# A change to a kernel

A Trainium2 kernel in Tile. Each change is traced through the code before it is run; then its result is given, and at the end why.

## The inputs

The reference program's inputs, by name, type and shape:

~~~text
x: float32 [625, 512]
src: int32 [20625]
dst: int32 [20625]
edge_type_2: int32 [20625]
L0_gnn_basis1: float32 [30, 512, 512]
L0_gnn_att1: float32 [2, 30]
L0_gnn_gate_w1: float32 [2, 512, 1]
L0_gnn_root1: float32 [512, 512]
L0_gnn_bias1: float32 [512]
L0_gnn_basis2: float32 [30, 512, 512]
L0_gnn_att2: float32 [2, 30]
L0_gnn_gate_w2: float32 [2, 512, 1]
L0_gnn_root2: float32 [512, 512]
L0_gnn_bias2: float32 [512]
L0_mix_W_qkv: float32 [512, 1536]
L0_mix_W_out: float32 [512, 512]
L0_mix_b_out: float32 [512]
L0_ffn_Wr: float32 [512, 8]
L0_ffn_br: float32 [8]
L0_ffn_W1: float32 [8, 512, 512]
L0_ffn_b1: float32 [8, 512]
L0_ffn_W2: float32 [8, 512, 512]
L0_ffn_b2: float32 [8, 512]
L1_gnn_W1: float32 [512, 128]
L1_gnn_b1: float32 [128]
L1_gnn_a1s: float32 [128]
L1_gnn_a1d: float32 [128]
L1_gnn_Wsk1: float32 [512, 128]
L1_gnn_bsk1: float32 [128]
L1_gnn_g1: float32 [128]
L1_gnn_be1: float32 [128]
L1_gnn_Wh1: float32 [16, 128, 512]
L1_gnn_bh1: float32 [16, 512]
L1_gnn_Wh2: float32 [16, 512, 128]
L1_gnn_bh2: float32 [16, 128]
L1_gnn_Wsk2: float32 [128, 1024]
L1_gnn_bsk2: float32 [1024]
L1_gnn_W2: float32 [128, 1024]
L1_gnn_b2: float32 [1024]
L1_gnn_a2s: float32 [1024]
L1_gnn_a2d: float32 [1024]
L1_gnn_g2: float32 [1024]
L1_gnn_be2: float32 [1024]
L1_gnn_Wsk3: float32 [1024, 512]
L1_gnn_bsk3: float32 [512]
L1_gnn_W3: float32 [1024, 512]
L1_gnn_b3: float32 [512]
L1_gnn_a3s: float32 [512]
L1_gnn_a3d: float32 [512]
L1_gnn_g3: float32 [512]
L1_gnn_be3: float32 [512]
L1_mix_Wq: float32 [512, 512]
L1_mix_Wkv: float32 [1024, 512]
L1_ffn_Wg: float32 [512, 8]
L1_ffn_W1: float32 [8, 512, 128]
L1_ffn_b1: float32 [8, 128]
L1_ffn_W2: float32 [8, 128, 512]
L1_ffn_b2: float32 [8, 512]
~~~

## The kernel

This version passes the check below. Parts that the changes do not touch are left out, as marked.

~~~python
from contextlib import ExitStack
import concourse.bass as bass
import concourse.tile as tile
from concourse import mybir
# ... lines 5 to 10 stand in the diff
AF = mybir.ActivationFunctionType
OP = mybir.AluOpType
AX = mybir.AxisListType
PSUM = bass.MemoryType.PSUM
N = 625
P = 125
NT = 5
D = 512
KD = 4
NE = 165
# ... lines 21 to 26 stand in the diff
NEAR = 2
SURE = 2
BANK = 512
NEG_BIG = -1.0e30
def cols(t):
    return slice(t * P, (t + 1) * P)
def ks(k):
    return slice(k * 128, (k + 1) * 128)
@with_exitstack
def kernel_body(ctx: ExitStack, tc: tile.TileContext, A, out: bass.AP):
    nc = tc.nc
    const = ctx.enter_context(tc.tile_pool(name="const", bufs=1))
    w8 = ctx.enter_context(tc.tile_pool(name="w8", bufs=4, side="right"))
    small = ctx.enter_context(tc.tile_pool(name="small", bufs=3))
    x = const.tile([P, NT, D], F32, name="x")
# ... lines 42 to 49 stand in the diff
    nc.gpsimd.memset(eps5, 1e-5)
    ones = const.tile([P, 1], F32, name="ones")
    nc.gpsimd.memset(ones, 1.0)
    turn = [0]
    scalar_only = [True]
    def evac(dst, src):
        turn[0] += 1
        if scalar_only[0] or turn[0] % 2:
            nc.scalar.copy(dst, src)
        else:
            nc.vector.tensor_copy(dst, src)
    def load_w(src, name="w"):
        k = src.shape[0] // 128
        t = w8.tile([128, k, src.shape[1]], F32, tag="w", name=name)
        nc.sync.dma_start(t, src.rearrange("(k p) m -> p k m", p=128))
        return t
# ... lines 66 to 69 left out
    def load_row(pool, src, name, p=P):
# ... lines 71 to 78 left out
    def layernorm(src, width, dst, g=None, be=None, leaky=False, tiles=range(NT)):
        for t in tiles:
            n = (width + BANK - 1) // BANK
            w = width // n
            st = small.tile([P, n, 6], F32, name="ln_st")
            for i in range(n):
                nc.vector.bn_stats(st[:, i, :], src(t)[:, i * w:(i + 1) * w])
            mv = small.tile([P, 2], F32, name="ln_mv")
            nc.vector.bn_aggr(mv, st)
            sd = small.tile([P, 1], F32, name="ln_sd")
            nc.scalar.activation(sd, mv[:, 1:2], AF.Sqrt, bias=eps5[:P])
            rs = small.tile([P, 1], F32, name="ln_rs")
            nc.vector.reciprocal(rs, sd)
            d = dst(t)
            if g is None:
                nc.vector.tensor_scalar(d, src(t), mv[:, 0:1], rs, op0=OP.subtract, op1=OP.mult)
            else:
                nc.vector.scalar_tensor_tensor(d, src(t), mv[:, 0:1], g, op0=OP.subtract, op1=OP.mult)
                nc.vector.scalar_tensor_tensor(d, d, rs, be, op0=OP.mult, op1=OP.add)
            if leaky:
                nc.vector.scalar_tensor_tensor(d, d, 0.2, d, op0=OP.mult, op1=OP.max)
    def transpose_rows(psum, src, dst, t, k0=0):
        n = src.shape[1] // 128
        pt = psum.tile([128, n, 128], F32, name="ps1")
        for k in range(n):
            nc.tensor.transpose(pt[:, k, :P], src[:, ks(k)], ident[:P, :P])
        evac(dst[:, k0:k0 + n, cols(t)], pt[:, :, :P])
    def mm_nodes(ps, pairs):
        m = pairs[0][0].shape[1]
        for lo, hi in ((0, BANK), (BANK, N)):
            for i, (l, r) in enumerate(pairs):
                nc.tensor.matmul(ps[:m, lo:hi], l, r[:, lo:hi], start=(i == 0),
                                 stop=(i == len(pairs) - 1))
    def mm(ps, pairs):
        for i, (l, r) in enumerate(pairs):
            nc.tensor.matmul(ps, l, r, start=(i == 0), stop=(i == len(pairs) - 1))
# ... lines 115 to 121 left out
    wpool = esrc.enter_context(tc.tile_pool(name="wmix", bufs=1))
    keep = esrc.enter_context(tc.tile_pool(name="keepA", bufs=2))
    featA = esrc.enter_context(tc.tile_pool(name="featA", bufs=1))
    basis_pool = esrc.enter_context(tc.tile_pool(name="basis", bufs=3))
    stage_pool = esrc.enter_context(tc.tile_pool(name="stage", bufs=2))
    rowsA = esrc.enter_context(tc.tile_pool(name="rowsA", bufs=1))
    adj = ExitStack()
    epool = adj.enter_context(tc.tile_pool(name="edges", bufs=1))
    ohp = adj.enter_context(tc.tile_pool(name="onehot", bufs=9))
    dec = adj.enter_context(tc.tile_pool(name="decode", bufs=1))
    aps = adj.enter_context(tc.tile_pool(name="adj_ps", bufs=1, space=PSUM))
    early2 = adj.enter_context(tc.tile_pool(name="ps2a", bufs=1, space=PSUM))
    early1 = adj.enter_context(tc.tile_pool(name="ps1a", bufs=2, space=PSUM))
    mps = adj.enter_context(tc.tile_pool(name="mix_ps", bufs=2, space=PSUM))
    banks = [early2, early1, lambda: mps.tile([128, D], F32, name="mix")]
    def two_banks():
        return banks[0].tile([128, 2 * BANK], F32, name="ps2")
    def one_bank():
        return banks[1].tile([128, BANK], F32, name="ps1")
    def mix_bank():
        return banks[2]()
    edges_i = epool.tile([P, 3, NE], I32, name="edges_i")
    for i, n in enumerate(("dst", "src", "edge_type_2")):
        for p in (slice(0, 112), slice(112, P)):
# ... lines 146 to 153 stand in the diff
    edges = epool.tile([P, 2, NE], F32, name="edges")
    nc.vector.tensor_copy(edges, edges_i[:, 0:2, :])
    iota_i = dec.tile([P, NW], I32, tag="vf", name="iota_i")
    nc.gpsimd.iota(iota_i, pattern=[[1, NW]], base=0, channel_multiplier=0)
    iota = epool.tile([P, NW], F16, name="iota")
    nc.vector.tensor_copy(iota, iota_i)
    def node_field():
        prod = epool.tile([P, NE], I32, name="prod")
        nc.vector.tensor_scalar(prod, edges_i[:, 1, :], 8389.0, None, op0=OP.mult)
# ... lines 163 to 165 left out
        nc.vector.scalar_tensor_tensor(d, tq, -float(P), edges[:, 1, :], op0=OP.mult, op1=OP.add)
        r2 = epool.tile([P, NE], F32, tag="prod", name="r2")
        nc.vector.tensor_scalar(r2, edges_i[:, 2, :], 0.0, 2.0, op0=OP.not_equal, op1=OP.mult)
# ... lines 169 to 175 left out
    main0 = aps.tile([128, BANK], F32, name="main")
    tail0 = aps.tile([128, NW - BANK], F32, name="tail")
    def count_group(g):
# ... lines 179 to 182 left out
        for c in range(c0, c0 + ODG):
            os_ = ohp.tile([P, NW], BF, name="os")
            nc.vector.tensor_scalar(os_, iota, edges[:, 0, c:c + 1], wfield[:, c:c + 1],
                                    op0=OP.is_equal, op1=OP.mult)
            nc.tensor.matmul(main0, od[:, c - c0, :], os_[:, :BANK], start=c == 0, stop=c == NE - 1)
            nc.tensor.matmul(tail0, od[:, c - c0, :], os_[:, BANK:], start=c == 0, stop=c == NE - 1)
    def decode_fields(main, tail):
        vf = dec.tile([P, NW], F32, name="vf")
        nc.scalar.copy(vf[:, :BANK], main[:P])
        nc.scalar.copy(vf[:, BANK:], tail[:P])
        mx = dec.tile([P, 2], F32, name="vmax")
        nc.vector.tensor_reduce(mx[:, 0:1], vf, AX.X, OP.max)
        nc.vector.tensor_scalar(mx[:, 1:2], mx[:, 0:1], float(4 ** 10), 1.0e6, op0=OP.is_ge, op1=OP.mult)
        vi = dec.tile([P, NW], I32, name="vi")
        nc.vector.tensor_scalar(vi, vf, float(2 ** 24 - 1), None, op0=OP.min)
        sums = dec.tile([P, 11], F32, name="sums")
# ... lines 199 to 206 stand in the diff
        return tot
    def not_counts(tot):
        ps = one_bank()
        nc.tensor.matmul(ps[:1, :1], ones, tot, start=True, stop=True)
# ... lines 211 to 219 stand in the diff
                nc.sync.dma_start(some[:, i:i + 1], A[n].rearrange("(p c) -> p c", p=P)[:, bass.ds(c, 1)])
            ends = dec.tile([P, 3 + NT], F32, name="some_f")
            nc.vector.tensor_copy(ends[:, 0:1], some[:, 0:1])
            nc.vector.tensor_scalar(ends[:, 2:3], some[:, 2:3], 0.0, None, op0=OP.not_equal)
            nc.vector.tensor_scalar(ends[:, 1:2], some[:, 2:3], 0.0, None, op0=OP.is_equal)
            for t in range(NT):
                nc.vector.tensor_scalar(ends[:, 3 + t:4 + t], some[:, 1:2], -float(t * P), None, op0=OP.add)
            os_ = [ohp.tile([P, NW], BF, name="os") for _ in range(2)]
            for r in range(2):
                nc.vector.tensor_scalar(os_[r], iota, ends[:, 0:1], ends[:, 1 + r:2 + r],
                                        op0=OP.is_equal, op1=OP.mult)
# ... lines 231 to 279 stand in the diff
        return pool.tile([128, KD, N], F32, tag="a", name=name)
    def ones_column(v):
        return v.rearrange("p (a b) -> p a b", b=129)
    def key_value_sums(kvb, kphi, v, p):
        ps = one_bank()
        mm(ps[:, :129], [(kphi[:, t, ks(p)], v[:, t, 129 * p:129 * p + 129]) for t in range(NT)])
# ... lines 286 to 289 left out
    def mixed_values(r, z, qT, kvb, t, times=None):
        ps = two_banks()
        for p in range(4):
            c = BANK * (p // 2) + 130 * (p % 2)
            mm(ps[:P, c:c + 130], [(qT[:, p, cols(t)], kvb[:, p, :])])
        o = ps[:P].rearrange("p (b c) -> p b c", c=BANK)[:, :, :260].rearrange("p b (i c) -> p b i c", c=130)
# ... lines 296 to 309 left out
    def key(t):
        ps = one_bank()
        mm(ps[:P], [(xnT[:, k, cols(t)], wk[:, k, :]) for k in range(KD)])
        feature_map(ps[:P], kphi[:, t, :D], dec, P, tag="part", bufs=3)
    def value(t):
        ps = one_bank()
        mm(ps[:P], [(xnT[:, k, cols(t)], wv[:, k, :]) for k in range(KD)])
        d = ones_column(v[:, t, :])
        nc.scalar.copy(d[:, :, :128], ps[:P].rearrange("p (a b) -> p a b", b=128))
        nc.gpsimd.memset(d[:, :, 128:129], 1.0)
    def query(m):
        ps = two_banks()
        mm_nodes(ps, [(wq[:, k, ks(m)], xnT[:, k, :]) for k in range(KD)])
        feature_map(ps[:, :N], qT[:, m, :], dec, 128, tag="part", bufs=3)
    pieces = [lambda f=f, t=t: f(t) for f in (key, value) for t in range(NT)]
    pieces += [lambda m=m: query(m) for m in range(KD)]
# ... lines 326 to 332 stand in the diff
        pick = rowsA.tile([NB, 128], F32, name="att_pick")
# ... lines 334 to 347 stand in the diff
        g = rowsA.tile([128, KD, 32], F32, name=f"gwp{i}")
        nc.gpsimd.memset(g, 0.0)
        nc.gpsimd.tensor_copy(g[:, :, 0:2], gw[i].rearrange("p (k r) -> p k r", r=2))
        gwp.append(g)
    strips = rowsA.tile([128, 2], F32, name="strips")
    nc.vector.tensor_reduce(strips, ident.rearrange("p (k c) -> p c k", k=4)[:, 0:2, :], AX.X, OP.add)
    row, part = (stage_pool.tile([128, D], F32, name="stage")[:1] for _ in range(2))
    nc.scalar.dma_start(row, A["L0_gnn_bias1"][None, :])
    bias3 = rowsA.tile([65, D], BF, name="bias3")
    nc.gpsimd.memset(bias3, 0.0)
    ones3 = rowsA.tile([65, P], BF, name="ones3")
    nc.gpsimd.memset(ones3, 1.0)
    for i in (0, 32, 64):
        nc.gpsimd.tensor_copy(bias3[i:i + 1, :], row)
# ... lines 362 to 375 stand in the diff
    for t in range(NT):
        transpose_rows(early1, xn[:, t, :], xnT, t)
# ... lines 378 to 390 stand in the diff
    mix()
# ... lines 392 to 398 stand in the diff
        count_any()
    adj.close()
    ps2 = ctx.enter_context(tc.tile_pool(name="ps2", bufs=2, space=PSUM))
    ps1 = ctx.enter_context(tc.tile_pool(name="ps1", bufs=4, space=PSUM))
    banks[:] = [ps2, ps1, one_bank]
    lpool = ctx.enter_context(tc.tile_pool(name="late", bufs=1, side="right"))
# ... lines 405 to 414 stand in the diff
            nc.tensor.matmul(ps[32 * k:32 * k + 32, :P], gwp[layer - 1][:, k, :], xnT[:, k, cols(t)],
                             start=True, stop=True)
        g = tmpA.tile([128, P], F32, name="gsum", bufs=2)
        nc.scalar.copy(g, ps[:, :P])
        return lambda: mm(psg[:P, 2 * t:2 * t + 2], [(g, strips)])
    def gates_of(psg):
# ... lines 421 to 445 stand in the diff
        late = gate_sums(psg, 1, t)
# ... lines 447 to 453 stand in the diff
    waiting = None
    for t in range(NT):
        r = attn[:, t, :]
        z = small.tile([P, 8], F32, name="z")
        mixed_values(r, z, qT, kvb, t)
# ... lines 459 to 502 stand in the diff
    nc.gpsimd.memset(zero, 0.0)
    for i in range(8 + EXTRA):
        nc.gpsimd.dma_start(xd[128 * i:128 * i + 128, :], zero)
    for i in range(7 + SURE, 8 + EXTRA):
        nc.gpsimd.dma_start(yd[128 * i:128 * i + 128, :], zero)
    def iota_row(width, step, base, name, pool=lpool):
        ti = pool.tile([P, width], I32, name=name + "_i")
        nc.gpsimd.iota(ti, pattern=[[step, width]], base=base, channel_multiplier=0)
# ... lines 511 to 514 left out
    first = iota_row(8, 128, -1, "first")
    blocks = iota_row(EXTRA, 1, 0, "blocks")
    before = lpool.tile([P, P], F32, name="before")
    make_upper_triangular(nc, before, val=1.0, diag=True)
# ... lines 519 to 537 left out
    pick = lpool.tile([P, NT], F32, name="pick")
    def routed(t):
        if t == NT - 1:
            logits.append(one_bank())
        mm(logits[-1][:P, 8 * t:8 * t + 8], [(xnT[:, k, cols(t)], wr[:, 8 * k:8 * k + 8]) for k in range(KD)])
    def chosen(ps, lo, hi):
        n, ts = hi - lo, slice(lo, hi)
        nc.vector.tensor_add(lg[:, ts, :], ps[:P, 8 * lo:8 * hi].rearrange("p (t e) -> p t e", e=8),
                             br[:, None, :].to_broadcast([P, n, 8]))
        nc.vector.tensor_reduce(mx[:, ts], lg[:, ts, :], AX.X, OP.max)
        nc.vector.tensor_tensor(oh[:, ts, :], lg[:, ts, :], mx[:, ts, None].to_broadcast([P, n, 8]), OP.is_equal)
        nc.vector.tensor_mul(oh[:, ts, :], oh[:, ts, :], down[:, None, :].to_broadcast([P, n, 8]))
        nc.vector.tensor_reduce(pick[:, ts], oh[:, ts, :], AX.X, OP.max)
# ... lines 551 to 568 stand in the diff
    routed(NT - 1)
    chosen(logits[1], NT - 1, NT)
    in_order.__exit__(None, None, None)
    esrc.close()
    lpool2 = ctx.enter_context(tc.tile_pool(name="late2", bufs=1, side="right"))
    up = iota_row(128, 1, 1, "up", lpool2)
    row_i = lpool2.tile([128, 1], I32, name="row_i")
    nc.gpsimd.iota(row_i, pattern=[[0, 1]], base=128 * (7 + SURE), channel_multiplier=1)
# ... lines 577 to 589 left out
    def softmax8(pool, ps, bias=None):
# ... lines 591 to 600 left out
        nc.vector.tensor_reduce(sm, lg, AX.X, OP.add)
# ... lines 602 to 604 left out
    def router(pool, wr, bias=None):
        ps = one_bank()
# ... lines 607 to 620 stand in the diff
        nc.vector.scalar_tensor_tensor(junk[:w.shape[0]], w, 1.0, a, op0=OP.mult, op1=OP.mult,
                                       accum_out=dst)
# ... lines 623 to 629 stand in the diff
        ps = one_bank()
        mm(ps[:P, 0:40], [(before, oh.rearrange("p t e -> p (t e)")),
                          (allp, past[:, :NT, :].rearrange("p t e -> p (t e)"))])
        pse = one_bank()
        mm(pse[:P, :8], [(allp, past[:, NT, :])])
# ... lines 635 to 638 left out
        def one_hot(e):
            sel = hp.tile([128, NT, 128], F32, tag="sel", name="sel", bufs=NEAR)[:P]
            nc.vector.tensor_tensor(sel, up[:, None, :].to_broadcast([P, NT, 128]),
                                    rk[:, :, e:e + 1].to_broadcast([P, NT, 128]), OP.is_equal)
            near.append(sel)
# ... lines 644 to 660 left out
        lo = rows.tile([P, NT], F32, name="lo")
        hi = rows.tile([P, NT], F32, name="hi")
# ... lines 663 to 668 left out
        nc.vector.scalar_tensor_tensor(hi, rank, 128.0, hi, op0=OP.is_gt, op1=OP.mult)
        nc.vector.tensor_add(lo, lo, rank)
        slot = rows.tile([P, NT], I32, name="slot")
# ... lines 672 to 674 left out
        def choices():
            done = rows.tile([1, EXTRA, 8], F32, name="done")
# ... lines 677 to 682 left out
            more = rows.tile([1, 1], I32, name="more")
# ... lines 684 to 689 left out
            return eid_i, more, top
        scatters = []
        for t in range(NT):
            sc = nc.gpsimd.indirect_dma_start(
                out=xd, out_offset=bass.IndirectOffsetOnAxis(ap=slot[:, t:t + 1], axis=0),
                in_=xn[:, t, :], in_offset=None)
            for other in scatters:
                tc.declare_no_dep(sc.ins, other.ins, reason="no slot is used twice")
            scatters.append(sc)
        eid_i, more, top = choices()
        def gathered(i):
            t = xgp.tile([128, D], F32, tag="xg", name="xg")
            nc.sync.dma_start(t, xd[128 * i:128 * i + 128, :])
            return t
        def bias_row(i):
            brow = hp.tile([128, D], F32, name="b2row")
# ... lines 706 to 712 stand in the diff
                brow = brows[i] if i in brows else bias_row(i)
                w1, w2 = weights[i] if i < 6 else load_expert(i, i)
                bias = b1[:, 4 * i:4 * i + 4]
            else:
                brow = hp.tile([128, D], F32, name="b2row")
                e = nc.values_load(eid_i[:, i - 8:i - 7], engines=(mybir.EngineType.SP,), min_val=0, max_val=7)
                with tc.high_priority(offset=400):
                    w1, w2 = load_expert(i, e)
                bias = hp.tile([128, 4], F32, name="b1x")
                nc.sync.dma_start(bias, A["L0_ffn_b1"].rearrange("p (e m) -> p e m", m=4)[:, e, :])
                nc.sync.dma_start(brow, A["L0_ffn_b2"][e].partition_broadcast(128))
            xgT = hp.tile([128, KD, 128], F32, name="xgT")
            pt = one_bank().rearrange("p (k q) -> p k q", q=128)
            if i < NEAR:
                for k in range(KD):
                    mm(pt[:, k, :], [(xn[:, t, ks(k)], near[i][:, t, :]) for t in range(NT)])
            else:
                src = xg[i] if i < 8 + SURE else gathered(i)
# ... lines 731 to 752 left out
        def scores():
            w = w8.tile([128, KD, 258], F32, tag="w", name="wl1")
            junk_pool.append(rows)
# ... lines 756 to 760 left out
            wl1.append(w)
        def last_rows():
            sf = rows.tile([P, NT], F32, name="sf")
            nc.vector.tensor_add(sf, lo, hi)
            ps = two_banks().rearrange("p (t q) -> p t q", q=128)
            for t in range(NT):
                nc.tensor.transpose(ps[:, t, :P], sf[:, t:t + 1].to_broadcast([P, 128]), ident[:P, :P])
            sel = hp.tile([128, NT, 128], F32, tag="sel", name="sel_last", bufs=NEAR)[:, :, :P]
            nc.vector.tensor_scalar(sel, ps[:, :NT, :P], last_row, None, op0=OP.is_equal)
            return sel
# ... lines 771 to 778 stand in the diff
            after = block(i)
            rest()
            rest = after
        ye = rest()
        full = nc.values_load(more, min_val=0, max_val=1)
        with tc.If(full > 0):
            for i in range(8 + SURE, 8 + EXTRA):
                block(i)()
        yg = [xgp.tile([128, D], F32, tag="xg", name="yg")[:P] for _ in range(NT)]
        for t in range(NT):
            nc.gpsimd.indirect_dma_start(out=yg[t], out_offset=None, in_=yd,
                                         in_offset=bass.IndirectOffsetOnAxis(ap=slot[:, t:t + 1], axis=0))
        held = []
        for t in range(NT):
            if t % 2 == 0:
                pair = two_banks() if t < NT - 1 else one_bank()
# ... lines 795 to 799 left out
    with ExitStack() as st:
        rows = st.enter_context(tc.tile_pool(name="rowsC", bufs=1))
        gp = st.enter_context(tc.tile_pool(name="gatC", bufs=2))
# ... lines 803 to 806 left out
        def source_row(s):
            ps = two_banks().rearrange("p (t q) -> p t q", q=128)
            for t in range(NT):
                nc.tensor.transpose(ps[:P, t, :P], s[:, t, 0:1].to_broadcast([P, P]), ident[:P, :P])
            sb = gp.tile([P, NT, P], F32, name="s_src", bufs=1)
            nc.scalar.copy(sb, ps[:P, :NT, :P])
            return sb.rearrange("p t q -> p (t q)")
        class Attention:
            def __init__(self, s):
                self.s, self.sb = s, source_row(s)
                self.den = small.tile([P, NT], F32, name="den")
                self.cT = g1p.tile([P, NT, N], F32, name="cT")
                self.w = []
                for t in range(NT):
                    self.tile(t)
                self.rd = small.tile([P, NT], F32, name="rd")
                nc.vector.reciprocal(self.rd, self.den)
            def tile(self, t):
# ... lines 825 to 831 stand in the diff
                leaky(e)
# ... lines 833 to 839 stand in the diff
                for j in range(NT):
                    nc.tensor.transpose(pt[:P, j, :P], w[:, cols(j)], ident[:P, :P])
                evac(self.cT[:, :, cols(t)], pt[:P, :NT, :P])
# ... lines 843 to 847 left out
        kphi = nodes_tile(mp, "kphi1")
        qT = mp.tile([128, KD, N], F32, name="qT1")
        w_ = {}
        def key(t):
            ps = one_bank()
            mm(ps[:P], [(xnT[:, k, cols(t)], w_["k"][:, k, :]) for k in range(KD)])
# ... lines 854 to 875 left out
        in_order = tc.manual_schedule(engines={mybir.EngineType.PE})
        in_order.__enter__()
        with ExitStack() as s1:
            lp = s1.enter_context(tc.tile_pool(name="gat1", bufs=1))
# ... lines 880 to 911 left out
            with tc.manual_schedule(engines={mybir.EngineType.DVE, mybir.EngineType.Activation}):
                for t in range(NT):
                    scaled(t, held[t])
                stats, pts, sums = {0: arrived(0)}, {}, {}
# ... lines 916 to 926 left out
            hp = s1.enter_context(tc.tile_pool(name="heads", bufs=2))
            key(0)
            fillers += [lambda: (key(1), key(2)), lambda: key(3), lambda: key(4), lambda: value(0), lambda: value(1)]
            att = Attention(sc1)
# ... lines 931 to 943 left out
            acc = lp.tile([128, N], F32, name="acc")
# ... lines 945 to 955 left out
            def second_half(h, hm):
                sg = acc if h == 0 else hp.tile([128, N], F32, name="sg")
# ... lines 958 to 980 left out
        with ExitStack() as s2:
            lp = s2.enter_context(tc.tile_pool(name="gat2", bufs=1))
# ... lines 983 to 994 left out
            with tc.tile_pool(name="rows2", bufs=1) as rp:
# ... lines 996 to 1024 left out
                att = Attention(sc2)
# ... lines 1026 to 1032 left out
                def second(t):
                    ps = two_banks()
                    for c in range(2):
                        mm(ps[:P, c * BANK:(c + 1) * BANK],
                           [(aT[:, cols(t)], wl2[:, 0, c * BANK:(c + 1) * BANK])])
                    nc.vector.scalar_tensor_tensor(y2[:, t, :], ps[:P], att.rd[:, t:t + 1], y2[:, t, :],
                                                   op0=OP.mult, op1=OP.add)
                    st6 = small.tile([P, 2, 6], F32, name="ln_st2")
                    for i in range(2):
                        nc.vector.bn_stats(st6[:, i, :], y2[:, t, i * BANK:(i + 1) * BANK])
                    mv = small.tile([P, 2], F32, name="ln_mv")
                    nc.vector.bn_aggr(mv, st6)
                    sd = small.tile([P, 1], F32, name="ln_sd")
                    nc.scalar.activation(sd, mv[:, 1:2], AF.Sqrt, bias=eps5[:P])
                    rs = small.tile([P, 2], F32, name="ln_rs2")
                    nc.vector.reciprocal(rs[:, 0:1], sd)
                    nc.vector.tensor_scalar(rs[:, 1:2], mv[:, 0:1], rs[:, 0:1], -1.0, op0=OP.mult, op1=OP.mult)
                    nc.scalar.activation(y2[:, t, :], y2[:, t, :], AF.Identity, scale=rs[:, 0:1], bias=rs[:, 1:2])
                def columns(t):
                    for c in range(2):
# ... lines 1053 to 1055 left out
                        for k in range(4 * c, 4 * c + 4):
                            nc.scalar.activation(y2T[:, k, cols(t)], pt[:, k % 4, :P], AF.Identity,
                                                 scale=gbT[:, k:k + 1], bias=gbT[:, 8 + k:9 + k])
# ... lines 1059 to 1078 left out
            lp = s2.enter_context(tc.tile_pool(name="gat3", bufs=1))
# ... lines 1080 to 1091 left out
            att = Attention(sc3)
# ... lines 1093 to 1111 left out
    with ExitStack() as st:
        rows = st.enter_context(tc.tile_pool(name="rowsE", bufs=1))
        hp = st.enter_context(tc.tile_pool(name="hD", bufs=2))
# ... lines 1115 to 1152 left out
        ps = one_bank()
# ... lines 1154 to 1156 left out
        first = hidden(0)
# ... lines 1158 to 1168 left out
        def summed(ps, t, es):
            for e in es:
                nc.tensor.matmul(ps[:P], hs[:, e, cols(t)], w2[e // 4][:, e % 4, :], start=e == 0, stop=e == 7)
# ... lines 1172 to 1199 left out
_RENAME = {"L1_mix_Wq": "L1_mix_WqT", "L1_mix_Wkv": "L1_mix_WkvT"}
def kernel(**inputs):
# ... lines 1202 to 1208 left out
    for name, a in inputs.items():
# ... lines 1210 to 1212 left out
        aps[_RENAME.get(name, name)] = nc.dram_tensor(
# ... lines 1214 to 1219 left out
~~~

## The check

Each version is built for the chip and then run in the instruction-level simulator with its race detector on. The run must end, and the outputs must be finite and agree with the reference within bounds. A version can fail by a data race, a semaphore race, a deadlock, NaN or inf, wrong values, a read of memory that it has not written, or a refusal by the build. The simulator fills memory that was never written with NaN and refuses most reads of bytes that still belong to an earlier tile. Tile gives a tile its slot at its first write; tiles of one tag take their slots in the order in which the code first writes them, while other ready work may be reordered; a deadlock over slots is found when the kernel is built. The race detector takes semaphore waits and drains, with what follows from them, as order. Queue order serves between TensorE's matmuls and transposes, except in the row-tile case below; on another engine it does not order a compute instruction's write after an earlier compute instruction's read, whatever the distance. It also counts as data races, when nothing orders them, two engines on one PSUM bank and 32-partition quadrant, reads included; two matmuls from different row tiles of one tiling mode into one bank and quadrant; and two Pool instructions in which different Q7 cores both read or both write the same 16 partitions, the cores being counted from each operand's start partition. A wait on an engine's compute instruction covers its earlier compute instructions. Most reads of SBUF or PSUM bytes last written under another tensor's name are refused, padding included.

## Change 1, to the kernel above

~~~diff
--- before.py
+++ after.py
@@ -5,6 +5,7 @@
 from concourse.masks import make_identity, make_upper_triangular
 from concourse._compat import with_exitstack
 F32 = mybir.dt.float32
+F32R = mybir.dt.float32r
 F16 = mybir.dt.float16
 BF = mybir.dt.bfloat16
 I32 = mybir.dt.int32
@@ -21,6 +22,7 @@
 ODG = 11
 NW = 626
 NB = 30
+PLAN = "PDDPDPDDPDPDDPDDPDP" + 19 * "D"
 BGROUPS = (15, 15)
 BROWS = 8
 EXTRA = 4
@@ -42,8 +44,7 @@
     xv = const.tile([P, NT, 4 * 129], F32, name="xn")
     xn = xv[:, :, :D]
     xnT = const.tile([128, KD, N], F32, name="xnT")
-    cnt0 = const.tile([P, NT, N], F32, name="cnt0")
-    cnt1 = const.tile([P, NT, N], F32, name="cnt1")
+    counts = [[const.tile([P, NW], F32R, tag=f"c{r}{t}", name=f"counts{r}{t}") for t in range(NT)] for r in range(2)]
     ident = const.tile([128, 128], F32, name="ident")
     make_identity(nc, ident)
     eps5 = const.tile([128, 1], F32, name="eps5")
@@ -146,8 +147,9 @@
             nc.sync.dma_start(edges_i[p, (1, 0, 2)[i], :], A[n].rearrange("(p c) -> p c", p=P)[p])
     for p in (slice(0, 112), slice(112, P)):
         nc.scalar.dma_start(x[p], A["x"].rearrange("(t p) o -> p t o", p=P)[p])
-    attT = rowsA.tile([NB, 2], F32, name="attT")
-    nc.sync.dma_start(attT, A["L0_gnn_att1"].rearrange("r b -> b r"))
+    attT = rowsA.tile([NB, 4], F32, name="attT")
+    for i in (1, 2):
+        nc.sync.dma_start(attT[:, 2 * i - 2:2 * i], A[f"L0_gnn_att{i}"].rearrange("r b -> b r"))
     att2 = rowsA.tile([128, 2 * NB], F32, name="att2")
     nc.sync.dma_start(att2, A["L0_gnn_att2"].rearrange("r b -> (r b)").partition_broadcast(128))
     gw = [load_small(rowsA, A[f"L0_gnn_gate_w{i}"], f"gw{i}") for i in (1, 2)]
@@ -199,8 +201,7 @@
         for k in range(10):
             part = dec.tile([P, NW], I32, name="part", bufs=3)
             nc.vector.tensor_scalar(part, vi, 2 * k, 3, op0=OP.arith_shift_right, op1=OP.bitwise_and)
-            nc.scalar.activation((cnt1 if k % 2 else cnt0)[:, k // 2, :], part[:, :N], AF.Copy,
-                                 accum_out=sums[:, k:k + 1])
+            nc.scalar.activation(counts[k % 2][k // 2], part, AF.Copy, accum_out=sums[:, k:k + 1])
         nc.vector.tensor_copy(sums[:, 10:11], mx[:, 1:2])
         tot = dec.tile([P, 1], F32, name="tot")
         nc.vector.tensor_reduce(tot, sums, AX.X, OP.add)
@@ -211,9 +212,14 @@
         flag = const.tile([1, 1], I32, name="flag")
         nc.vector.tensor_scalar(flag, ps[:1, :1], float(P * NE), None, op0=OP.not_equal)
         return flag
+    cexact = tc.dram_tile([2 * NT, P, NW], F32, name="cexact")
+    cover = tc.dram_tile([2 * NT, P, NW], F32, name="cover")
     def count_any():
-        nc.gpsimd.memset(cnt0, 0.0)
-        nc.gpsimd.memset(cnt1, 0.0)
+        held = [w8.tile([128, KD * D], F32, tag="w", name="whole") for _ in range(3)]
+        whole = [held[i // 3][:P, NW * (i % 3):NW * (i % 3) + NW] for i in range(9)]
+        whole.append(dec.tile([P, NW], F32, tag="vf", name="whole9"))
+        for c in whole:
+            nc.gpsimd.memset(c, 0.0)
         with tc.For_i(0, NE, 1) as c:
             some = dec.tile([P, 3], I32, name="some")
             for i, n in enumerate(("src", "dst", "edge_type_2")):
@@ -231,49 +237,62 @@
             for t in range(NT):
                 od = ohp.tile([P, 128], BF, name="od", bufs=1)
                 nc.vector.tensor_scalar(od, iota[:, :128], ends[:, 3 + t:4 + t], None, op0=OP.is_equal)
-                for r, cnt in ((0, cnt0), (1, cnt1)):
+                for r in range(2):
+                    cnt = whole[NT * r + t]
                     main = aps.tile([128, BANK], F32, name="main")
                     tail = aps.tile([128, NW - BANK], F32, name="tail")
                     nc.tensor.matmul(main, od, os_[r][:, :BANK], start=True, stop=True)
                     nc.tensor.matmul(tail, od, os_[r][:, BANK:], start=True, stop=True)
-                    nc.vector.tensor_add(cnt[:, t, :BANK], cnt[:, t, :BANK], main[:P])
-                    nc.vector.tensor_add(cnt[:, t, BANK:], cnt[:, t, BANK:], tail[:P, :N - BANK])
-    def mix_bases_1(wpool):
-        w = wpool.tile([128, 2, KD * D], F32, name="wmix")
-        src = A["L0_gnn_basis1"].rearrange("b (i c) o -> i b c o", c=BROWS)
-        acc = [None]
-        def step(q):
+                    nc.vector.tensor_add(cnt[:, :BANK], cnt[:, :BANK], main[:P])
+                    nc.vector.tensor_add(cnt[:, BANK:], cnt[:, BANK:], tail[:P])
+        for i, c in enumerate(whole):
+            nc.sync.dma_start(cexact[i], c)
+            short = counts[i // NT][i % NT]
+            nc.vector.tensor_copy(short, c)
+            nc.vector.tensor_sub(c, c, short.bitcast(F32))
+            nc.sync.dma_start(cover[i], c)
+    class Bases:
+        def __init__(self, layer, wpool, slices=KD):
+            self.w = wpool and wpool.tile([128, 2, KD * D], F32, name="wmix")
+            self.layer, self.slices, self.acc = layer, slices, None
+        def rows_of(self, q):
             i0, g = 4 * (q // 2), q % 2
             n, b0 = BGROUPS[g], sum(BGROUPS[:g])
-            k = BROWS * n
+            src = A[f"L0_gnn_basis{self.layer}"].rearrange("b (i c) o -> i b c o", c=BROWS)
             bt = basis_pool.tile([128, KD, D], F32, name="basis")
             for j in range(4):
-                nc.sync.dma_start(bt[:k, j, :], src[i0 + j, b0:b0 + n])
+                nc.sync.dma_start(bt[:BROWS * n, j, :], src[i0 + j, b0:b0 + n])
+            return bt
+        def product(self, q, bt):
+            i0, g = 4 * (q // 2), q % 2
+            k = BROWS * BGROUPS[g]
             if g == 0:
-                acc[0] = mix_bank()
+                self.acc = mix_bank()
             for j in range(4):
-                nc.tensor.matmul(acc[0][32 * j:32 * j + 32, :], att1[g][:k], bt[:k, j, :],
+                nc.tensor.matmul(self.acc[32 * j:32 * j + 32, :], atts[self.layer][g][:k], bt[:k, j, :],
                                  start=(g == 0), stop=(g == 1))
             if g == 1:
                 sg = stage_pool.tile([128, D], F32, name="stage")
-                nc.scalar.copy(sg, acc[0])
+                nc.scalar.copy(sg, self.acc)
                 for j in range(4):
                     k, p0 = (i0 + j) // 16, 8 * ((i0 + j) % 16)
-                    nc.gpsimd.dma_start(w[p0:p0 + 8, :, k * D:(k + 1) * D], sg[32 * j:32 * j + 16, :])
-        return w, [lambda q=q: step(q) for q in range(32)]
-    def mix_bases_2(wpool):
-        w = wpool.tile([128, 2, KD * D], F32, name="wmix")
-        for b in range(NB):
+                    nc.gpsimd.dma_start(self.w[p0:p0 + 8, :, k * D:(k + 1) * D], sg[32 * j:32 * j + 16, :])
+        def basis(self, b):
+            n = KD - self.slices
             bt = basis_pool.tile([128, KD, D], F32, name="basis")
-            nc.sync.dma_start(bt, A["L0_gnn_basis2"][b].rearrange("(k p) o -> p k o", p=128))
-            bf = bt.rearrange("p k o -> p (k o)")
+            nc.sync.dma_start(bt[:, :n, :], A[f"L0_gnn_basis{self.layer}"][b, 128 * self.slices:, :]
+                              .rearrange("(k p) o -> p k o", p=128))
+            return bt
+        def add(self, b, bt):
+            n = KD - self.slices
+            bf = bt[:, :n, :].rearrange("p k o -> p (k o)")
             for r in range(2):
                 c = att2[:, r * NB + b:r * NB + b + 1]
+                w = self.w[:, r, self.slices * D:]
                 if b == 0:
-                    nc.vector.tensor_scalar_mul(w[:, r, :], bf, c)
+                    nc.vector.tensor_scalar_mul(w, bf, c)
                 else:
-                    nc.vector.scalar_tensor_tensor(w[:, r, :], bf, c, w[:, r, :], op0=OP.mult, op1=OP.add)
-        return w
+                    nc.vector.scalar_tensor_tensor(w, bf, c, w, op0=OP.mult, op1=OP.add)
     def nodes_tile(pool, name):
         return pool.tile([P, NT, D], F32, tag="a", name=name)
     def feats_tile(pool, name):
@@ -326,7 +345,7 @@
     in_order = tc.manual_schedule(engines={mybir.EngineType.PE})
     in_order.__enter__()
     count_group(0)
-    att1 = []
+    atts = {1: [], 2: []}
     b0 = 0
     for n in BGROUPS:
         k = BROWS * n
@@ -334,14 +353,16 @@
         nc.vector.tensor_copy(pick[:, :k].rearrange("p (b c) -> p b c", b=n),
                               ident[:NB, b0:b0 + n, None].to_broadcast([NB, n, BROWS]))
         ps = one_bank()
-        nc.tensor.matmul(ps[:k, :2], pick[:, :k], attT, start=True, stop=True)
+        nc.tensor.matmul(ps[:k, :4], pick[:, :k], attT, start=True, stop=True)
         mask = rowsA.tile([128, BROWS], F32, name="att_mask", bufs=2)
         nc.vector.tensor_reduce(mask[:k], ident[:k, :k].rearrange("p (b c) -> p c b", b=n), AX.X, OP.add)
-        a = rowsA.tile([128, 32], F32, name=f"att1_{b0}")
-        nc.gpsimd.memset(a, 0.0)
-        for r in range(2):
-            nc.vector.tensor_scalar_mul(a[:k, r:2 * BROWS:2], mask[:k], ps[:k, r:r + 1])
-        att1.append(a)
+        for layer in (1, 2):
+            a = rowsA.tile([128, 32], F32, name=f"att{layer}_{b0}")
+            nc.gpsimd.memset(a, 0.0)
+            for r in range(2):
+                i = 2 * layer - 2 + r
+                nc.vector.tensor_scalar_mul(a[:k, r:2 * BROWS:2], mask[:k], ps[:k, i:i + 1])
+            atts[layer].append(a)
         b0 += n
     gwp = []
     for i in range(2):
@@ -362,14 +383,16 @@
         if i < 64:
             nc.gpsimd.tensor_copy(part, bias3[i:i + 1, :])
             nc.gpsimd.tensor_sub(row, row, part)
-    wm1, steps = mix_bases_1(wpool)
+    first_bases = Bases(1, wpool)
+    wm1 = first_bases.w
+    steps = list(range(8 * KD))
     def mix(n=1):
-        for step in steps[:n]:
-            step()
+        for q in steps[:n]:
+            first_bases.product(q, first_bases.rows_of(q))
         del steps[:n]
     mix()
     count_group(1)
-    mix()
+    mix(2)
     wk = load_w(A["L0_mix_W_qkv"][:, 512:1024], "wk")
     layernorm(lambda t: x[:, t, :], D, lambda t: xn[:, t, :])
     count_group(2)
@@ -378,13 +401,11 @@
     for g in range(2, NE // ODG):
         if g > 2:
             count_group(g)
-        mix(2 if g % 3 == 0 else 1)
+        mix(2)
         if g == 3:
             wv = load_w(A["L0_mix_W_qkv"][:, 1024:1536], "wv")
         if g == 6:
             wq = load_w(A["L0_mix_W_qkv"][:, 0:512], "wq")
-        if g == 9:
-            root = load_w(A["L0_gnn_root1"], "root1")
         for _ in range(0 if g == 2 else 2 if g in (5, 8) else 1):
             pieces.pop(0)()
     tot = decode_fields(main0, tail0)
@@ -392,7 +413,27 @@
     for p in range(4):
         key_value_sums(kvb, kphi, v, p)
         mix(p % 2)
+    assert not steps
     flag = not_counts(tot)
+    second_bases = Bases(2, None, 1)
+    plan = list(PLAN)
+    assert plan.count("P") == 8 and plan.count("D") == NB
+    loaded, done = [], {"P": 0, "D": 0}
+    def load_next():
+        if len(loaded) < len(plan):
+            kind = plan[len(loaded)]
+            i = plan[:len(loaded)].count(kind)
+            loaded.append(second_bases.rows_of(i) if kind == "P" else second_bases.basis(i))
+    def second(kinds):
+        for kind in kinds:
+            n = sum(done.values())
+            assert plan[n] == kind
+            bt, i = loaded[n], done[kind]
+            (second_bases.product if kind == "P" else second_bases.add)(i, bt)
+            done[kind] += 1
+            load_next()
+    for _ in range(3):
+        load_next()
     in_order.__exit__(None, None, None)
     again = nc.values_load(flag, min_val=0, max_val=1)
     with tc.If(again > 0):
@@ -405,10 +446,10 @@
     wpool2 = esrc.enter_context(tc.tile_pool(name="wmix2", bufs=1))
     act = esrc.enter_context(tc.tile_pool(name="actR", bufs=2))
     tmpA = esrc.enter_context(tc.tile_pool(name="tmpR", bufs=1))
-    in_order = tc.manual_schedule(engines={mybir.EngineType.PE})
+    in_order = tc.manual_schedule(engines={mybir.EngineType.PE, mybir.EngineType.DVE, mybir.EngineType.SP})
     in_order.__enter__()
-    root2 = load_w(A["L0_gnn_root2"], "root2")
-    wout = load_w(A["L0_mix_W_out"], "wout")
+    root = load_w(A["L0_gnn_root1"], "root1")
+    second_bases.w = wm2 = wpool2.tile([128, 2, KD * D], F32, name="wmix")
     def gate_sums(psg, layer, t):
         ps = one_bank()
         for k in range(KD):
@@ -421,25 +462,40 @@
         gate = tmpA.tile([P, NT, 2], F32, name="gate")
         nc.scalar.activation(gate.rearrange("p t r -> p (t r)"), psg[:P, :2 * NT], AF.Sigmoid)
         return gate
-    def aggregated(layer, gate, between=lambda: None):
-        yT = []
-        for r, cnt in ((0, cnt0), (1, cnt1)):
-            gx = nodes_tile(act, f"gx{layer}_{r}")
-            for t in range(NT):
-                nc.scalar.activation(gx[:, t, :], xn[:, t, :], AF.Copy, scale=gate[:, t, r:r + 1])
-            y = keep.tile([128, KD, N], F32, tag="a", name=f"yT{layer}_{r}")
-            for m in range(KD):
-                ps = two_banks()
-                mm_nodes(ps, [(gx[:, t, ks(m)], cnt[:, t, :]) for t in range(NT)])
-                evac(y[:, m, :], ps[:, :N])
-                between()
-            yT.append(y)
-        return yT
+    def messages(layer, gate, wm, between=""):
+        parts = [[pool.tile([P, NT, D], F32R, tag="a", name=f"z{layer}{r}{j}") for j in range(2)]
+                 for r, pool in enumerate((keep, act))]
+        between = iter(between.split("|"))
+        for t in range(NT):
+            for r, (hi, lo) in enumerate(parts):
+                ps = one_bank()
+                mm(ps[:P], [(xnT[:, k, cols(t)], wm[:, r, k * D:(k + 1) * D]) for k in range(KD)])
+                g = gate[:, t, r:r + 1]
+                nc.scalar.activation(hi[:, t, :], ps[:P], AF.Copy, scale=g)
+                nc.vector.scalar_tensor_tensor(lo[:, t, :], ps[:P], g, hi[:, t, :].bitcast(F32),
+                                               op0=OP.mult, op1=OP.subtract)
+                second(next(between, ""))
+        return parts
+    def over(parts, open_banks):
+        with tc.If(again > 0):
+            for i in range(2 * NT):
+                r, t = i // NT, i % NT
+                for j, ps in enumerate(open_banks):
+                    c = stage_pool.tile([128, D], F32, tag="stage", name="c")[:P, :P]
+                    nc.sync.dma_start(c, cover[i][:, cols(j)])
+                    cr = stage_pool.tile([128, D], F32R, tag="stage", name="cr")[:P, :P]
+                    nc.vector.tensor_copy(cr, c)
+                    for part in parts[r]:
+                        nc.tensor.matmul(ps[:P], cr, part[:, t, :], start=False, stop=False)
+    def summed(parts, t):
+        return [(cnt[j][:, cols(t)], part[:, j, :]) for cnt, ps in zip(counts, parts)
+                for j in range(NT) for part in ps]
     def dense(ps, pairs, first, last):
         for i, (l, r) in enumerate(pairs):
             nc.tensor.matmul(ps[:P], l, r, start=first and i == 0, stop=last and i == len(pairs) - 1)
-    def relation_pairs(yT, wm, t):
-        return [(yT[r][:, k, cols(t)], wm[:, r, k * D:(k + 1) * D]) for r in range(2) for k in range(KD)]
+    def five_banks():
+        a, b, c = two_banks(), two_banks(), one_bank()
+        return [a[:, :BANK], a[:, BANK:], b[:, :BANK], b[:, BANK:], c]
     psg = one_bank()
     waiting = None
     for t in range(NT):
@@ -447,7 +503,7 @@
         if waiting:
             waiting()
         waiting = late
-    mix()
+    second("P")
     waiting()
     gate = gates_of(psg)
     attn = nodes_tile(act, "attn")
@@ -459,44 +515,50 @@
         if waiting:
             waiting()
         waiting = lambda r=r, t=t: transpose_rows(ps1, r, qT, t)
-        mix()
+        second({0: "D", 2: "D", 4: "P"}.get(t, ""))
     waiting()
     attnT = qT
-    yT1 = aggregated(1, gate, mix)
-    mix(len(steps))
+    root2 = load_w(A["L0_gnn_root2"], "root2")
+    wout = load_w(A["L0_mix_W_out"], "wout")
+    z = messages(1, gate, wm1, "D|P|D|DP|D|PD|D|PD|D|PD")
+    second("P")
     for n in ("L0_gnn_bias2", "L0_mix_b_out"):
         row = stage_pool.tile([128, D], F32, name="stage")
         nc.sync.dma_start(row[:P], A[n].partition_broadcast(P))
         for t in range(NT):
             nc.gpsimd.tensor_add(x[:, t, :], x[:, t, :], row[:P])
-    wm2 = mix_bases_2(wpool2)
     psg = one_bank()
     sums = []
-    for t in range(NT):
-        ps = one_bank()
+    banks5 = five_banks()
+    for ps in banks5:
         dense(ps, [(ones3, bias3)], True, False)
+    over(z, banks5)
+    for t, ps in enumerate(banks5):
         dense(ps, [(xnT[:, k, cols(t)], root[:, k, :]) for k in range(KD)], False, False)
         if t:
             transpose_rows(ps1, xn[:, t - 1, :], xnT, t - 1)
-        dense(ps, relation_pairs(yT1, wm1, t), False, True)
-        with tc.high_priority(offset=400):
-            nc.scalar.activation(xn[:, t, :], ps[:P], AF.Relu)
+        dense(ps, summed(z, t), False, True)
+        nc.scalar.activation(xn[:, t, :], ps[:P], AF.Relu)
         if sums:
             sums.pop()()
         if t:
             sums.append(gate_sums(psg, 2, t - 1))
+        second("DD")
     def own_pairs(t):
         return ([(xnT[:, k, cols(t)], root2[:, k, :]) for k in range(KD)]
                 + [(attnT[:, k, cols(t)], wout[:, k, :]) for k in range(KD)])
-    begun = {0: one_bank()}
-    dense(begun[0], own_pairs(0), True, False)
+    banks5 = five_banks()
+    dense(banks5[0], own_pairs(0), True, False)
     transpose_rows(ps1, xn[:, 4, :], xnT, 4)
-    begun[1] = one_bank()
-    dense(begun[1], own_pairs(1), True, False)
+    second("DD")
+    dense(banks5[1], own_pairs(1), True, False)
     sums.pop()()
     gate_sums(psg, 2, 4)()
     gate = gates_of(psg)
-    yT2 = aggregated(2, gate)
+    for t in range(2, NT):
+        second("DD")
+        dense(banks5[t], own_pairs(t), True, False)
+    second((len(plan) - sum(done.values())) * "D")
     xd = tc.dram_tile([(8 + EXTRA) * 128, D], F32, name="xd")
     yd = tc.dram_tile([(8 + EXTRA) * 128, D], F32, name="yd")
     zero = stage_pool.tile([128, D], F32, name="stage")
@@ -551,18 +613,16 @@
         nc.vector.tensor_tensor(oh[:, ts, :], oh[:, ts, :], pick[:, ts, None].to_broadcast([P, n, 8]), OP.is_equal)
         for t in range(lo, hi):
             nc.vector.tensor_add(past[:, t + 1, :], past[:, t, :], oh[:, t, :])
-    for t in range(NT):
-        ps = begun[t] if t in begun else one_bank()
-        if t not in begun:
-            dense(ps, own_pairs(t), True, False)
+    z = messages(2, gate, wm2)
+    over(z, banks5)
+    for t, ps in enumerate(banks5):
+        dense(ps, summed(z, t), False, True)
+        nc.vector.tensor_add(x[:, t, :], x[:, t, :], ps[:P])
+        layernorm(lambda t: x[:, t, :], D, lambda t: xn[:, t, :], tiles=[t])
+        if t:
+            transpose_rows(ps1, xn[:, t - 1, :], xnT, t - 1)
         if t > 1:
             routed(t - 2)
-        dense(ps, relation_pairs(yT2, wm2, t), False, True)
-        with tc.high_priority(offset=400):
-            nc.vector.tensor_add(x[:, t, :], x[:, t, :], ps[:P])
-            layernorm(lambda t: x[:, t, :], D, lambda t: xn[:, t, :], tiles=[t])
-        if t:
-            transpose_rows(ps1, xn[:, t - 1, :], xnT, t - 1)
     routed(NT - 2)
     chosen(logits[0], 0, NT - 1)
     transpose_rows(ps1, xn[:, NT - 1, :], xnT, NT - 1)
@@ -607,14 +667,32 @@
         for t in range(NT):
             mm(ps[:P, 8 * t:8 * t + 8], [(xnT[:, k, cols(t)], wr[:, 8 * k:8 * k + 8]) for k in range(KD)])
         return softmax8(pool, ps[:P, :8 * NT].rearrange("p (t e) -> p t e", e=8), bias)
-    cnt, neg = cnt0, cnt1
     def loops_added(behind):
         far = lpool2.tile([P, 1], F32, name="far")
         nc.vector.tensor_scalar(far, behind[:, 0:1], 0.0, NEG_BIG, op0=OP.mult, op1=OP.add)
+        def spare(name):
+            return hp.tile([128, NT, 128], F32, tag="sel", name=name, bufs=NEAR).rearrange("p t q -> p (t q)")[:P, :NW]
+        free = [f"c{r}{t}" for t in range(NT) for r in range(2)]
+        cnt, neg = [], []
         for t in range(NT):
-            nc.gpsimd.tensor_add(cnt0[:, t, :], cnt0[:, t, :], cnt1[:, t, :])
-            nc.gpsimd.tensor_add(cnt0[:, t, cols(t)], cnt0[:, t, cols(t)], ident[:P, :P])
-            nc.vector.tensor_scalar(cnt1[:, t, :], cnt0[:, t, :], 0.0, far, op0=OP.is_equal, op1=OP.mult)
+            both = spare("both") if t == 0 else const.tile([P, NW], F32, tag=free.pop(0), name=f"cnt{t}")
+            nc.gpsimd.tensor_add(both, counts[0][t].bitcast(F32), counts[1][t].bitcast(F32))
+            if t == 0:
+                first = const.tile([P, NW], F32, tag=free.pop(0), name="cnt0")
+                nc.gpsimd.tensor_copy(first, both)
+                both = first
+            cnt.append(both)
+        with tc.If(again > 0):
+            for t in range(NT):
+                nc.sync.dma_start(cnt[t], cexact[t])
+                more = spare("more")
+                nc.sync.dma_start(more, cexact[NT + t])
+                nc.gpsimd.tensor_add(cnt[t], cnt[t], more)
+        for t in range(NT):
+            nc.gpsimd.tensor_add(cnt[t][:, cols(t)], cnt[t][:, cols(t)], ident[:P, :P])
+            neg.append(const.tile([P, NW], F32, tag=free.pop(0), name=f"neg{t}"))
+            nc.vector.tensor_scalar(neg[t], cnt[t], 0.0, far, op0=OP.is_equal, op1=OP.mult)
+        return [c[:, :N] for c in cnt], [c[:, :N] for c in neg]
     junk_pool = []
     def weight_dot(dst, w, a):
         junk = junk_pool[-1].tile([128, w.shape[1]], BF, tag="junk", name="junk", bufs=1)
@@ -623,7 +701,7 @@
     with ExitStack() as st:
         rows = st.enter_context(tc.tile_pool(name="rowsB", bufs=1))
         gather_pool = ExitStack()
-        xgp = gather_pool.enter_context(tc.tile_pool(name="xgp", bufs=8 + SURE - NEAR, side="right"))
+        xgp = gather_pool.enter_context(tc.tile_pool(name="xgp", bufs=7 + SURE - NEAR, side="right"))
         wexp = st.enter_context(tc.tile_pool(name="wexp", bufs=8))
         hp = st.enter_context(tc.tile_pool(name="hB", bufs=3))
         weights += [load_expert(i, i) for i in (1, 2)]
@@ -706,7 +784,7 @@
             nc.sync.dma_start(brow, A["L0_ffn_b2"][i].partition_broadcast(128))
             return brow
         brows = {i: bias_row(i) for i in range(3)}
-        xg = [None] * NEAR + [gathered(i) for i in range(NEAR, 8 + SURE)]
+        xg = [None] * NEAR + [gathered(i) for i in range(NEAR, 7 + SURE)] + [None]
         weights += [load_expert(i, i) for i in (3, 4, 5)]
         def block(i):
             if i < 8:
@@ -771,8 +849,9 @@
         rest = block(0)
         for i in range(1, 8 + SURE):
             if i == 3:
-                loops_added(slot)
+                cnt, neg = loops_added(slot)
             if i == 4:
+                xg[7 + SURE] = gathered(7 + SURE)
                 sel_last = last_rows()
             if i == 7 + SURE:
                 scores()
@@ -825,7 +904,7 @@
                 sd = self.s[:, t, 1:2]
                 w = gp.tile([P, N], F32, name="gat_w")
                 m = small.tile([P, 3], F32, name="gat_m")
-                nc.vector.tensor_tensor_reduce(out=w, in0=neg[:, t, :], in1=self.sb, op0=OP.add, op1=OP.max,
+                nc.vector.tensor_tensor_reduce(out=w, in0=neg[t], in1=self.sb, op0=OP.add, op1=OP.max,
                                                scale=1.0, scalar=-3.0e38, accum_out=m[:, 0:1])
                 e = gp.tile([P, N], F32, name="gat_e")
                 nc.scalar.activation(e, w, AF.Identity, bias=sd, scale=1.0)
@@ -833,7 +912,7 @@
                 nc.vector.tensor_scalar(m[:, 1:2], m[:, 0:1], sd, -1.0, op0=OP.add, op1=OP.mult)
                 nc.vector.scalar_tensor_tensor(m[:, 2:3], m[:, 1:2], 0.2, m[:, 1:2], op0=OP.mult, op1=OP.min)
                 nc.scalar.activation(e, e, AF.Exp, bias=m[:, 2:3])
-                nc.vector.tensor_tensor_reduce(out=w, in0=e, in1=cnt[:, t, :], op0=OP.mult, op1=OP.add,
+                nc.vector.tensor_tensor_reduce(out=w, in0=e, in1=cnt[t], op0=OP.mult, op1=OP.add,
                                                scale=1.0, scalar=0.0, accum_out=self.den[:, t:t + 1])
                 pt = two_banks().rearrange("p (t q) -> p t q", q=128)
                 fill()
~~~

### Trace

1. Hunks in order.
- F32R and PLAN are added.
- cnt0/cnt1 become ten const tiles `counts[r][t]`, [125,626] F32R, tags c00..c14.
- attT grows to 4 columns.
- decode_fields writes `counts`.
- Two DRAM tiles, cexact and cover, appear, and count_any is rebuilt on w8 and dec slots.
- mix_bases_1 and mix_bases_2 become class Bases (tags basis, stage; mix_bank).
- atts covers both layers.
- The mix counts change, and three basis loads are issued early.
- The second in-order span now takes PE, DVE and SP.
- `aggregated` becomes `messages`, `over` and `summed`, with five_banks.
- The layer loops are rewritten.
- loops_added reuses the c tags.
- xgp shrinks from 8 to 7 slots, and gathered(9) moves to i == 4.
- Attention indexes lists.

2. Does decode fill every column that is read? `nc.scalar.activation(counts[k % 2][k // 2], part, AF.Copy, ...)` writes all 626 columns. For k=0 the target is counts[0][0], for k=5 counts[1][2], for k=9 counts[1][4]. The accumulator now includes column 625. iota compares it with node numbers below 625, so os_ is 0 there and the sum in tot is unchanged. Field values 0 to 3 survive any rounding to F32R.

3. Does PLAN hold 8 P and 30 D? "PDDPDPDDPDPDDPDDPDP" has P at positions 1, 4, 6, 9, 11, 14, 17, 19: eight, with eleven D. Adding 19 gives 30, for 38 in all.
The calls run P; D, D, P at t = 0, 2, 4; then D|P|D|DP|D|PD|D|PD|D|PD; then P. Joined, that is P D D P D P D D P D P D D P D D P D P, equal to the first 19. The D calls follow: 5×2, 2, 3×2 make 18, done is 37, and the final `(len(plan) - sum(done.values())) * "D"` issues one. No assert fires.

4. Does `assert not steps` hold? The mix calls give 1 + 2, then g = 2..14 gives 13×2 = 26, then 1, then p%2 over four p gives 2. The sum is 32 = 8·KD.

5. Is wm2 complete before messages(2)? P steps q = 0..7 cover i = 0..15, so k = 0 and p0 = 0, 8, ..., 120: slice 0 of both r, on all 128 partitions. `self.w[:, r, 512:]` is written by add at b = 0 and updated through b = 29. basis(b) loads rows 128 to 511 as [128,3,512], and add reads `bt[:, :n, :]`, the same region. Product reads only `bt[:k]`, k = 120, which rows_of wrote. atts[2] comes from columns 2 and 3 of ps, and attT columns 2:4 are loaded by the second DMA.

6. Can the basis ring (3 slots) lock with SP in order? Loads 0 to 2 are preloaded. `load_next()` runs after use n and requests tile n+3, which needs only tile n's earlier reader on PE or DVE. No use of tile n waits on a later SP load. At n = 37 the length test stops the loads.

7. w8, 4 slots. The count path allocates wk, wv, wq, then in the If three "whole" tiles. The 14 pieces are popped by g = 14 (twelve trips, two of them doubled), so wk, wv and wq have had their last readers. Each "whole" holds 3·626 = 1878 of 2048 columns; the tenth uses dec's vf slot. Then root, root2 and wout follow, three live. This closes.

8. keep and act, 2 slots each. z1 takes two keep slots at t = 0. The removed yT1 and yT2 also needed both keep slots while qT was live as attnT, so qT lies elsewhere; the feature lines are left out. In act, attn holds one slot. Its last readers are the transposes finished by `waiting()` before messages, so the fourth z tile gets that slot. z2 needs z1 released: z1's last reads are `summed(z, t)` for t = 0..4, earlier in PE order.

9. PSUM. ps2 is 2×2 banks and ps1 is 4 banks: 8. In layer 1, five_banks takes both ps2 tiles and one ps1. psg, a transpose and a gate sum need at most three more: four. All P are finished by then, so no mix bank is open. In messages(1), one acc plus the rotating ps fits. In layer 2, c, logits[0] and up to two transposes make four.
Each member of banks5 is a whole 2 KiB bank, and the first matmul has start=True (bias3 in layer 1, own_pairs in layer 2). The Trainium skill's PSUM page says a first matmul clears only its own bank over the quadrants it writes, so the five open groups cannot erase each other.

10. Are the F32R operands legal? hi is written by an ACT copy and lo by a DVE op, both into F32R; counts by ACT, or by `tensor_copy(short, c)` in the If; cr by `tensor_copy(cr, c)`. No DMA lands in an F32R tile, and both matmul operands are F32R. Plain arithmetic reads use `.bitcast(F32)`. lo has one PSUM input (ps) and one SBUF input. The stationary width of 125 is odd; the Trainium skill does not say that F32R restricts it. The output stays fp32 in PSUM, 512 columns. Splitting into hi + lo keeps the product's precision, since counts are exact or corrected by cover.

11. Is the algebra unchanged? Earlier the kernel computed cnt^T (gate·x), then W. Now z = gate·(xW), then cnt^T z. Source tile j uses `cnt[j][:, cols(t)]` against part[:, j, :], and gate scales source rows. `over` uses cover[r·5+t][:, cols(j)] with part[:, t, :] into bank j, the same orientation. xnT is read in full by messages(1) before transpose_rows(t-1) overwrites it. Its column block t-1 is rewritten after that block's root product.

12. The If inside the in-order span: over runs under `again > 0` with open PSUM groups. It allocates c and cr on stage (2 slots): c2 waits for c1's copy, cr2 for cr1's matmuls, all earlier. cover is written in count_any under the same register value, so no unwritten DRAM is read. How the builder treats an If inside manual_schedule is not printed.

13. loops_added. free is c00, c10, c01, c11, c02, c12, c03, c13, c04, c14. At t = 0 the sum goes to a spare sel slot (near[0] last used in block 0), then is copied to c00, whose counts[0][0] has been read. At t = 1, c10 was read at t = 0; at t = 4, c02 was read at t = 2. neg takes c12 to c14, all read. Each tile is written over 626 columns before reading. The spare "more" tiles precede sel_last at i == 4 on that tag.

14. xgp: gathered 2..8 is seven tiles. gathered(9) at i == 4 needs xg[2], whose reader block(2) was called at i = 2. The list has 10 entries. block(9) finds xg[9].

15. Final layer-2 loop: transposes of t-1, then routed(t-2). At t = 2 block 0 was transposed at t = 1. routed(3) follows the loop and block 3 was transposed at t = 4.

16. Space: const gains 40 bytes before padding, rowsA about 264, and xgp gives back 2048. The totals cannot be formed.

17. Weighing: no fault was met. The riskiest new access is the reuse of the c tags for cnt and neg, closed by the order of `free.pop(0)` behind the adds that read each slot. What remains open is the If in an in-order span, the odd F32R width and a tight SBUF. The forecast is that the version passes; a build refusal is the likeliest failure.

Verdict before the run: it passes the check (chance of passing: 74 in 100).

### Result

The version passed the check.

## Why change 1 passed

A near version deadlocked:

~~~text
DeadlockException: Deadlock detected!
Tile c_2190 (needed by I-2189, BassTileConditionalBlock from kernel.py::482) is waiting for a slot of tag 'basis' of pool 'basis' (bufs=3); all of that tag's slots are held by basis_2148, basis_2152, basis_2164.
If the tiles on a line above must be live at the same time, raise bufs= for their tag or give some of them another tag.
  line 1281, in kernel: with _tile.TileContext(nc) as tc:
~~~

From that version to this one (the hunks that bear on the fault; 12 others are left out):

~~~diff
--- before.py
+++ after.py
@@ -483,13 +481,13 @@
             for i in range(2 * NT):
                 r, t = i // NT, i % NT
-                c = basis_pool.tile([128, KD, D], F32, tag="basis", name="c").rearrange("p k o -> p (k o)")
-                nc.sync.dma_start(c[:P, :NW], cover[i])
-                cr = basis_pool.tile([128, KD * D], F32R, tag="basis", name="cr")
-                nc.vector.tensor_copy(cr[:P, :NW], c[:P, :NW])
                 for j, ps in enumerate(open_banks):
+                    c = stage_pool.tile([128, D], F32, tag="stage", name="c")[:P, :P]
+                    nc.sync.dma_start(c, cover[i][:, cols(j)])
+                    cr = stage_pool.tile([128, D], F32R, tag="stage", name="cr")[:P, :P]
+                    nc.vector.tensor_copy(cr, c)
                     for part in parts[r]:
-                        nc.tensor.matmul(ps[:P], cr[:P, cols(j)], part[:, t, :], start=False, stop=False)
+                        nc.tensor.matmul(ps[:P], cr, part[:, t, :], start=False, stop=False)
     def summed(parts, t):
-        return [(cnt[:, j, cols(t)], part[:, j, :]) for cnt, ps in zip((cnt0, cnt1), parts)
+        return [(cnt[j][:, cols(t)], part[:, j, :]) for cnt, ps in zip(counts, parts)
                 for j in range(NT) for part in ps]
     def dense(ps, pairs, first, last):
~~~

The riskiest place is `over(z, banks5)`, an If block that needs slots for its own tiles while the basis ring is full. Before layer 1's call, 19 entries of PLAN have been used (8 P, 11 D) and `load_next()` has requested 22, so three basis tiles, all D, stand loaded and unread. Their readers are the first two `second("DD")` calls of the loop that follows `over`, and DVE is in manual order.

The near version took `c` and `cr` from `basis_pool` with tag "basis". Its message says exactly this: `c_2190`, needed by a `BassTileConditionalBlock`, waits for a slot of 'basis' (bufs=3), all held by `basis_2148`, `basis_2152`, `basis_2164`. With the plan printed here, those can be freed only by adds placed after the block.

This version writes `stage_pool.tile([128, D], F32, tag="stage", name="c")`. The stage users of the second in-order span before the block end before it: the four `sg` tiles of the eight P products (only a product with `g == 1` makes one) and the two bias rows. In layer 2 the `zero` tile is released by its DMAs. Two slots suffice inside, since `c` ends at the copy and `cr` at the matmuls.

The deciding rule comes from the message and the language's treatment of an If as one scheduling unit. The near version differs in other lines too; the stage move alone was not run.

The trace in hindsight. The forecast was right, though the decisive danger was only half examined. Step 6 checked the basis ring and step 12 the stage slots inside the If. Neither set the three unread basis loads beside `over`, nor named who holds stage on entry; step 9's remark that all P are finished gives most of that. Step 17 ranked the c tags as riskiest instead.

One small false step was found. Step 6 says that the length test stops the loads at n = 37; with three loads ahead, the use n = 34 requests the last tile, 37, and the test stops the loads from n = 35 on. Nothing else rests on that number.

Step 8 rested partly on left-out feature lines, and step 16 could form no total. The pass settles, for the build, the If inside manual scheduling and the SBUF space, and for the build and simulator the 125-wide F32R stationary operand. It settles nothing about the chip.

To carry over. When an If block in a manually ordered span allocates tiles, count which slots of that tag are held on entry by prefetched tiles whose readers come after the block.
